# A change to a kernel

A Trainium2 kernel in raw Bass. Each change is traced through the code before it is run; then its result is given, and at the end why.

## The inputs

The reference program's inputs, by name, type and shape:

~~~text
x: float32 [32, 128, 128]
ctx_768: float32 [32, 120, 96]
g_xattn: float32 [2]
g_ffn: float32 [2]
L0_xattn_Wq: float32 [128, 128]
L0_xattn_bq: float32 [128]
L0_xattn_Wk: float32 [96, 128]
L0_xattn_bk: float32 [128]
L0_xattn_Wv: float32 [96, 128]
L0_xattn_bv: float32 [128]
L0_xattn_Wo: float32 [128, 128]
L0_xattn_bo: float32 [128]
L0_ffn_gate_w: float32 [64, 128]
L0_ffn_gate_bias: float32 [64]
L0_ffn_eg_w: float32 [64, 64, 128]
L0_ffn_eu_w: float32 [64, 64, 128]
L0_ffn_ed_w: float32 [64, 128, 64]
L0_ffn_sg_w: float32 [128, 128]
L0_ffn_su_w: float32 [128, 128]
L0_ffn_sd_w: float32 [128, 128]
L1_xattn_Wq: float32 [128, 1024]
L1_xattn_Wk: float32 [96, 1024]
L1_xattn_Wv: float32 [96, 1024]
L1_xattn_Wo: float32 [1024, 128]
L1_xattn_bo: float32 [128]
L1_ffn_g1: float32 [128]
L1_ffn_g2: float32 [128]
L1_ffn_w_down: float32 [128, 64]
L1_ffn_wq: float32 [64, 64]
L1_ffn_wk: float32 [64, 64]
L1_ffn_wv: float32 [64, 64]
L1_ffn_w_up: float32 [64, 128]
L1_ffn_router_w: float32 [128, 8]
L1_ffn_w1: float32 [8, 128, 256]
L1_ffn_w2: float32 [8, 256, 128]
L1_ffn_w3: float32 [8, 128, 256]
~~~

## The kernel

This version passes the check below. Parts that the changes do not touch are left out, as marked.

~~~python
from contextlib import ExitStack, contextmanager
import numpy as np
import concourse.bass as bass
from concourse import mybir
F32 = mybir.dt.float32
F32R = mybir.dt.float32r
F16 = mybir.dt.float16
BF16 = mybir.dt.bfloat16
I32 = mybir.dt.int32
ALU = mybir.AluOpType
ACT = mybir.ActivationFunctionType
AX = mybir.AxisListType
P = 128
NB = 32
NQ = NB // 4
D = 128
# ... lines 17 to 19 left out
HG = 4
NG = H // HG
EPS = 1e-5
CLAMP = 1e4
A_SCALE = 8 ** -0.5
C_DH = 64
E0, I0 = 64, 64
E1, I1 = 8, 256
LAT = 64
def wait(eng, sem, count):
    if isinstance(count, int) and count <= 0:
        return
    eng.wait_ge(sem, count)
@contextmanager
def stepped(eng, start, end, step):
    with eng.Fori(start // step, end // step) as k:
        yield k * step
def absent(base, k, items):
    return isinstance(base, int) and not 0 <= base + k < items
def keep_high(eng, high, x):
    return eng.tensor_copy(high.bitcast(F32R), x)
def keep_low(eng, low, x, high):
    return eng.tensor_tensor(low.bitcast(F32R), x, high, ALU.subtract)
def split_product(pe, out, w, x, start=True, stop=True):
    pe.matmul(out, w[0].bitcast(F32R), x[0].bitcast(F32R), start=start, stop=False)
    pe.matmul(out, w[1].bitcast(F32R), x[0].bitcast(F32R), start=False, stop=False)
    return pe.matmul(out, w[0].bitcast(F32R), x[1].bitcast(F32R), start=False, stop=stop)
def build(nc, x, ctxT, gx, gf, w, consts, out, stop_after=99):
    top = ExitStack()
    with top:
        def sb(name, shape, dt=F32, ctx=top):
            return ctx.enter_context(nc.sbuf_tensor(name, shape, dt))
        in_use = []
        def sem(name):
            in_use.append(nc.alloc_semaphore(name))
            return in_use[-1]
# ... lines 56 to 59 left out
        banks = top.enter_context(nc.psum_tensor("bank", [P, 8, 512], F32))
        bank = [banks[:, i, :] for i in range(8)]
        X = sb("X", [P, NB, D])
        XC = sb("XC", [P, NB, D])
        stat = sb("stat", [P, 4, NB])
        ident = sb("ident", [P, P])
        ones = sb("ones", [P, P])
        gates = sb("gates", [P, 4])
        tg = sb("tg", [P, 4])
# ... lines 69 to 72 left out
        small = {}
# ... lines 74 to 76 left out
        for name, shape in (("a_wq", [D, D]), ("a_wk", [DC, D]), ("a_wv", [DC, D]),
                            ("a_bq", [D, 1]), ("a_bk", [D, 1]), ("a_wo", [D, D]), ("a_gate", [D, E0]),
                            ("sgT", [D, D]), ("suT", [D, D]), ("sdT", [D, D]),
                            ("c_wv", [DC, H * C_DH]), ("g1", [D, 1]), ("g2", [D, 1]),
                            ("d_down", [D, 2 * LAT]), ("d_rot", [2 * LAT, 4 * P]), ("d_v", [2 * LAT, P]), ("d_up8", [D, D]), ("d_router", [D, E1])):
# ... lines 82 to 84 left out
        b_combD = nc.dram_tensor("b_comb", (E0, NB * P), F32, kind="Internal").ap()
        e_combD = nc.dram_tensor("e_comb", (E1, NB * P), F32, kind="Internal").ap()
# ... lines 87 to 89 left out
        gb0 = sb("gb0", [P, E0])
# ... lines 91 to 164 left out
        def stats(tag, bias=None, second=False, src=X, setup=None):
            s_bn = sem(tag + "_tile_stats")
            s_mv = sem(tag + "_mean_and_variance")
            s_msq = sem(tag + "_mean_squares")
            s_cen = sem(tag + "_centred")
            s_rs = sem(tag + "_rstd")
            s_exp = sem(tag + "_exponent_set")
            own = ExitStack()
            bn = sb(tag + "_bn", [P, NB, 6], ctx=own)
            mv = sb(tag + "_mv", [P, NB, 2], ctx=own)
# ... lines 175 to 241 left out
                self.s_scaled = sem(tag + "_scaled")
                self.s_turned = sem(tag + "_turned")
                self.s_xs = sem(tag + "_xs")
                self.s_used = sem(tag + "_xs_used")
            def scale(self, dve, q, u):
                wait(dve, self.s_turned, q - 1)
                dve.tensor_tensor(self.xn[u][:], XC[:, bass.ds(q * 4, 4), :],
                                  stat[:, 3, bass.ds(q * 4, 4)].unsqueeze(2).broadcast_to([P, 4, D]),
                                  ALU.mult).then_inc(self.s_scaled, 1)
            def turn(self, pe, q, u):
                pe.wait_ge(self.s_scaled, q + 1)
                wait(pe, self.s_xs, q - 1)
                for j in range(4):
                    t = pe.transpose(self.banks[u][:, j * P:(j + 1) * P], self.xn[u][:, j, :], ident[:])
                t.then_inc(self.s_turned, 1)
# ... lines 257 to 264 left out
        def quads_ahead(eng, before, body, most=2):
# ... lines 266 to 273 left out
        def over_quads(eng, body):
            body(0, 0)
            body(1, 1)
            with stepped(eng, 2, NQ, 2) as q:
                body(q, 0)
                body(q + 1, 1)
        def attend_both_ways(tag, ctx, Q, K, V, nk, wo, dst, sums=None):
# ... lines 281 to 595 left out
                def _(sp):
                    sp.dma_start(out.rearrange("b t d -> t b d"), X[:]).then_inc(s_dump, 16)
                    sp.wait_ge(s_dump, 16)
# ... lines 599 to 606 left out
        own = ExitStack()
        norm = Norm("a", own, bank[0:2])
# ... lines 609 to 625 left out
            def _(sp):
                def body(q, u):
                    wait(sp, s_v, q - 1)
                    sp.dma_start(cs[u][:], ctxT[bass.ds(q * 4, 4)].rearrange("b e t -> e b t")).then_inc(s_cs[u], 16)
                over_quads(sp, body)
# ... lines 631 to 675 left out
                def before():
                    dve.wait_ge(s_kzero, 1)
                    norm.scale(dve, 0, 0)
                    norm.scale(dve, 1, 1)
# ... lines 680 to 695 left out
        own = ExitStack()
# ... lines 697 to 701 left out
        def experts(tag, XT, combD, s_stored, wg, wu, wd, units, share, start_from_zero, YT):
# ... lines 703 to 746 left out
            with nc.Block() as block:
# ... lines 748 to 813 left out
                def _(pe):
# ... lines 815 to 824 left out
                    def pair(gr, c, wb, before, prepare=False):
                        for j in range(8):
                            n = unit(gr, c, j)
                            u = j % 4
                            x_parts = [t[:, bass.ds((c + j // 4) * 512, 512)] for t in XT]
# ... lines 830 to 860 left out
                def _(dve):
                    def add(gr, c, k):
# ... lines 863 to 869 left out
                    def pair(gr, c, wb, before, prepare=False):
                        for j in range(8):
# ... lines 872 to 881 left out
                            dve.tensor_tensor(hid[j % 2][:], gate_b[j % 4][:], gu[j % 2][:], ALU.mult).then_inc(s_p, 1)
# ... lines 883 to 893 left out
        def add_experts(tag, YT, gate, store):
# ... lines 895 to 897 left out
            s_t = sem(tag + "_turned")
            s_x = sem(tag + "_added")
            s_st = sem(tag + "_stored")
            with nc.Block() as block:
                @block.scalar
                def _(act):
                    def body(q, u):
                        wait(act, s_t, q - 1)
                        act.activation(ys[u][:], YT[:, bass.ds(q * 512, 512)], ACT.Copy,
                                       scale=gate).then_inc(s_ys, 1)
                    over_quads(act, body)
# ... lines 909 to 918 left out
                def _(dve):
                    def body(q, u):
                        dve.wait_ge(s_t, q + 1)
                        d = X[:, bass.ds(q * 4, 4), :].rearrange("p b d -> p (b d)")
                        dve.tensor_tensor(d, bank[u][:], d, ALU.add).then_inc(s_x, 1)
                    over_quads(dve, body)
                if store:
                    @block.sync
                    def _(sp):
                        def body(q, u):
                            sp.wait_ge(s_x, q + 1)
                            sp.dma_start(out[bass.ds(q * 4, 4)].rearrange("b t d -> t b d"),
                                         X[:, bass.ds(q * 4, 4), :]).then_inc(s_st, 16)
                        over_quads(sp, body)
                        sp.wait_ge(s_st, 16 * NQ)
            own.close()
        BIG = 1e30
        def pad_top(pool, t, first, total, last_sem):
# ... lines 937 to 1034 stand in the diff
                self.eng, self.s, self.n = eng, s, start
            def carried(self, i):
                self(i)
                self.eng.memset(token[:], 0.0)
            def __call__(self, i):
# ... lines 1040 to 1193 stand in the diff
        moe.close()
        renew_semaphores()
        if stop_after == 2:
            return dump()
        stats("c_stat", bias=bo1)
        att = ExitStack()
        XT = [sb(f"c_XT_{part}", [P, NB * P], ctx=att) for part in ("high", "low")]
        own = ExitStack()
        norm = Norm("cn", own, bank[0:2])
        s_xhigh = sem("cn_high")
        with nc.Block() as block:
            @block.tensor
            def _(pe):
                over_quads(pe, lambda q, u: norm.turn(pe, q, u))
            @block.scalar
            def _(act):
                def body(q, u):
                    act.wait_ge(norm.s_turned, q + 1)
                    act.activation(XT[0][:, bass.ds(q * 512, 512)].bitcast(F32R), bank[u][:], ACT.Copy).then_inc(s_xhigh, 1)
                over_quads(act, body)
            @block.vector
            def _(dve):
                def low(q, u):
                    dve.wait_ge(s_xhigh, q + 1)
                    chunk = bass.ds(q * 512, 512)
                    keep_low(dve, XT[1][:, chunk], bank[u][:], XT[0][:, chunk]).then_inc(norm.s_xs, 1)
# ... lines 1220 to 1229 left out
        own = ExitStack()
        def parts(name, shape, count=None):
# ... lines 1232 to 1237 left out
        xs = parts("c_xs", [P, P], 2)
# ... lines 1239 to 1242 left out
        shift = sb("c_shift", [P, 8, HG], ctx=own)
# ... lines 1244 to 1246 left out
        key_b, side_b, score_b, turn_b, out_b = bank[0], bank[1], bank[2:4], bank[4:6], bank[6:8]
# ... lines 1248 to 1252 left out
        s_xs = sem("c_xs_placed")
# ... lines 1254 to 1257 left out
        s_shift = sem("c_shift_ready")
# ... lines 1259 to 1274 left out
        def value_columns(t, half):
            first = t[:].rearrange("p h c -> p (h c)")[:, half * 8 * P:half * 8 * P + C_DH]
            first = first.unsqueeze(1).unsqueeze(1)
            return bass.AP(first.tensor, first.offset, [list(first.ap[0]), [2 * P, 4], [P + C_DH, 2], [1, C_DH]])
        with nc.Block() as block:
            @block.sync
            def _(sp):
                def body(b, u):
                    wait(sp, s_cl, b - 1)
                    wait(sp, s_key, b * 4 - 4)
                    sp.dma_start(cs[u][:], ctxT[b] if isinstance(b, int) else
                                 ctxT[bass.ds(b, 1)].rearrange("b e t -> e (b t)")).then_inc(s_cs[u], 16)
# ... lines 1287 to 1391 left out
            def _(act):
                act.wait_ge(s_vzero, 1)
                def slot(bb, j):
# ... lines 1395 to 1408 left out
                    if here(bb, j - 1):
# ... lines 1410 to 1414 left out
                        for h in range(HG):
                            i = act.activation(prob[k][:, h, :], score_b[g % 2][:, h * NKV:(h + 1) * NKV], ACT.Exp,
                                               bias=shift[:, k, h:h + 1], accum_out=sums[:, k, h:h + 1])
# ... lines 1418 to 1471 left out
        Z = XC
# ... lines 1473 to 1476 left out
        own = ExitStack()
        norm = Norm("d", own, bank[0:2], gain=small["g1"])
# ... lines 1479 to 1481 left out
        part = [sb(f"d_part{i}", [P, 4, 512], ctx=own) for i in range(2)]
# ... lines 1483 to 1491 left out
        with nc.Block() as block:
# ... lines 1493 to 1507 left out
            def _(pe):
# ... lines 1509 to 1519 left out
                def before():
                    norm.turn(pe, 0, 0)
                    down(0, 0)
                    pe.wait_ge(s_wl, 1)
# ... lines 1524 to 1540 left out
            def _(act):
                def latents(q, u):
                    act.wait_ge(norm.s_used, q + 1)
                    wait(act, s_v, q - 1)
                    act.activation(lat[u][:].bitcast(F32R), bank[2][:], ACT.Copy).then_inc(s_lh, 1)
                def before():
                    norm.copy(act, 0, 0)
                    latents(0, 0)
                def body(q, u, ahead):
# ... lines 1550 to 1553 left out
                    act.activation(V[:, bass.ds(q * 512, 512)], bank[3][:], ACT.Copy).then_inc(s_vcopy, 1)
                quads_ahead(act, before, body, 1)
            @block.vector
            def _(dve):
                def low_latents(q, u):
                    dve.wait_ge(s_lh, q + 1)
                    keep_low(dve, lat[u][LAT:P], bank[2][LAT:P, :], lat[u][LAT:P]).then_inc(s_lat, 1)
                def before():
                    keep_high(dve, wrot_high[:].rearrange("p k d -> p (k d)"), small["d_rot"][:]).then_inc(s_wh, 1)
                    norm.scale(dve, 0, 0)
                    norm.scale(dve, 1, 1)
                    low_latents(0, 0)
                def body(q, u, ahead):
                    wait(dve, s_sum, 2 * q - 2)
                    for k in range(4):
                        if k == 3 and ahead:
                            low_latents(q + 1, 1 - u)
                        dve.wait_ge(s_rot, 4 * q + k + 1)
                        dve.tensor_tensor(part[u][:, k, :].rearrange("p (b t) -> p b t", b=4),
                                          bank[4 + k][:].rearrange("p (b t) -> p b t", b=4),
                                          rope[:, k, :].unsqueeze(1).broadcast_to([P, 4, P]), ALU.mult).then_inc(s_part, 1)
                    if ahead == 2:
                        norm.scale(dve, q + 2, u)
                quads_ahead(dve, before, body)
        own.close()
        own = ExitStack()
# ... lines 1580 to 1651 stand in the diff
def constants():
    head = (np.arange(P) % 32) // 8
    headsel = (head[:, None] == np.arange(HG)[None, :]).astype(np.float32)
    row = np.arange(P) % 32
    maxsel = ((row < 8)[:, None] & ((row % HG)[:, None] == np.arange(HG)[None, :])).astype(np.float32)
    d = np.arange(P) % 8
    inv = (np.float32(1.0) / np.float32(10000.0) ** (np.arange(0, 4, 2, dtype=np.float32) / np.float32(4))).astype(np.float32)
    ang = (np.arange(P, dtype=np.float32)[None, :] * inv[np.minimum(d // 2, 1)][:, None]).astype(np.float32)
# ... lines 1660 to 1664 left out
    return {"ident": np.eye(P, dtype=np.float32), "headsel": headsel, "maxsel": maxsel, "rope": rope, "causal": causal, "causalT": np.ascontiguousarray(causal.T)}
def layout(i):
    t = np.ascontiguousarray
    n = {k: np.asarray(v) for k, v in i.items()}
    up8 = np.zeros((H, 8, D), np.float32)
    up8[:, 0:4] = n["L1_ffn_w_up"].reshape(H, 4, D)
# ... lines 1671 to 1696 left out
def kernel(stop_after=99, **inputs):
# ... lines 1698 to 1708 left out
    m, weights, consts = declare(main), declare(w), declare(constants())
# ... lines 1710 to 1713 left out
~~~

## The check

Each version is built for the chip and then run in the instruction-level simulator with its race detector on. The run must end, and the outputs must be finite and agree with the reference within bounds. A version can fail by a data race, a semaphore race, a deadlock, NaN or inf, wrong values, a read of memory that it has not written, or a refusal by the build. The simulator fills memory that was never written with NaN and refuses most reads of bytes that still belong to an earlier tile.

## Change 1, to the kernel above

~~~diff
--- before.py
+++ after.py
@@ -937,98 +937,193 @@
             for k in range(first, total):
                 i = pool.memset(t[:, :, k:k + 1], BIG * (k - first + 1))
             i.then_inc(last_sem, 1)
-        def route(tag, ctx, XT, combD, s_stored, norm, gateT, ne, logits_to_scores, comb):
+        def settle(tag, ctx, src, centred, gain, XT, combD, s_stored, gateT, ne, comb, scores, shared=None):
+            bn = sb(f"{tag}_bn", [P, NB, 6], ctx=ctx)
+            mv = sb(f"{tag}_mv", [P, NB, 2], ctx=ctx)
+            var = sb(f"{tag}_var", [P, NB], ctx=ctx)
+            rstd = sb(f"{tag}_rstd", [P, NB], ctx=ctx)
+            shift = sb(f"{tag}_shift", [P, NB], ctx=ctx)
+            negmean = sb(f"{tag}_negmean", [P, NB], ctx=ctx)
+            root = sb(f"{tag}_root", [P, 4], ctx=ctx)
+            xn = [sb(f"{tag}_xn{i}", [P, 4, D], ctx=ctx) for i in range(2)]
+            xs = [sb(f"{tag}_xs{i}", [P, 512], ctx=ctx) for i in range(2)]
+            width = comb[0].shape[2]
+            turns = 4 * width // P
+            stage = [sb(f"{tag}_stage{i}", [P, turns * P], ctx=ctx) for i in range(2)]
+            s_bn = sem(tag + "_tile_stats")
+            s_mv = sem(tag + "_mean_and_variance")
+            s_var = sem(tag + "_variance_ready")
+            s_root = sem(tag + "_root_set")
+            s_rs = sem(tag + "_rstd")
+            s_shift = sem(tag + "_shift_ready")
+            s_scaled = sem(tag + "_scaled")
+            s_turned = sem(tag + "_turned")
+            s_xhigh = sem(tag + "_xt_high")
+            s_xs = sem(tag + "_xs")
+            s_xt = sem(tag + "_xt_split")
             s_logit = sem(tag + "_logits")
-            s_xhigh = sem(tag + "_xt_high")
-            s_xt = sem(tag + "_xt_stored")
             s_cb = sem(tag + "_comb_ready")
             s_ct = sem(tag + "_comb_turned")
             s_cc = sem(tag + "_comb_copied")
-            width = comb[0].shape[2]
-            turns = 4 * width // P
-            stage = [sb(f"{tag}_stage{i}", [P, turns * P], ctx=ctx) for i in range(2)]
-            cbank = bank[4:6]
-            router_b = bank[2:4]
-            def comb_free(dve, q):
-                wait(dve, s_ct, q - 1)
+            turn_b = bank[0:2]
+            logits = [bank[2 + i][:, 0:4 * ne] for i in range(2)]
+            turned_comb = [bank[i][:, 0:turns * P] for i in range(2)]
+            kw = {} if gain is None else {"scale": gain[:, 0:1]}
             with nc.Block() as block:
-                dve_scores, act_scores, pool_setup = logits_to_scores(router_b, s_logit, comb_free, s_cb)
-                @block.gpsimd
-                def _(pool):
-                    pool_setup(pool)
-                    def low_tokens(q, u):
-                        pool.wait_ge(s_xhigh, q + 1)
-                        pool.wait_ge(norm.s_xs, q + 1)
-                        chunk = bass.ds(q * 512, 512)
-                        keep_low(pool, XT[1][:, chunk], norm.xs[u][:], XT[0][:, chunk]).then_inc(s_xt, 1)
-                    def body(q, u, ahead):
-                        if ahead:
-                            low_tokens(q + 1, 1 - u)
-                    quads_ahead(pool, lambda: low_tokens(0, 0), body, 1)
-                @block.tensor
-                def _(pe):
-                    def router(q, u):
-                        norm.turn(pe, q, u)
-                        pe.wait_ge(norm.s_xs, q + 1)
-                        wait(pe, s_cb, q - 1)
-                        for j in range(4):
-                            t = pe.matmul(router_b[u][:, j * ne:(j + 1) * ne], norm.xs[u][:, j * P:(j + 1) * P], gateT[:],
-                                          start=True, stop=True)
-                        t.then_inc(s_logit, 1)
-                    def turn_comb(q, u):
-                        pe.wait_ge(s_cb, q + 1)
-                        wait(pe, s_cc, q - 1)
-                        for k in range(turns):
-                            t = pe.transpose(cbank[u][:, k * P:(k + 1) * P],
-                                             comb[u][:].rearrange("p j e -> p (j e)")[:, k * P:(k + 1) * P], ident[:])
-                        t.then_inc(s_ct, 1)
-                    def body(q, u, ahead):
-                        if ahead:
-                            router(q + 1, 1 - u)
-                        turn_comb(q, u)
-                    quads_ahead(pe, lambda: router(0, 0), body, 1)
-                @block.scalar
-                def _(act):
-                    def body(q, u):
-                        act.wait_ge(norm.s_turned, q + 1)
-                        wait(act, s_xt, q - 1)
-                        wait(act, s_logit, q - 1)
-                        kw = {} if norm.gain is None else {"scale": norm.gain[:, 0:1]}
-                        act.activation(XT[0][:, bass.ds(q * 512, 512)].bitcast(F32R), norm.banks[u][:], ACT.Copy,
-                                       **kw).then_inc(s_xhigh, 1)
-                        act.activation(norm.xs[u][:], norm.banks[u][:], ACT.Copy, **kw).then_inc(norm.s_xs, 1)
-                        act_scores(act, q, u)
-                    def store_comb(q, u):
-                        act.wait_ge(s_ct, q + 1)
-                        wait(act, s_stored[u], (q - u) * 32)
-                        act.activation(stage[u][:], cbank[u][:, 0:turns * P], ACT.Copy).then_inc(s_cc, 1)
-                        act.wait_ge(s_cc, q + 1)
+                dve_scores, act_scores, pool_scores, pool_setup, s_scored = scores(logits, s_logit, s_cb)
+                @block.sync
+                def _(sp):
+                    for q in range(NQ):
+                        sp.wait_ge(s_cc, q + 1)
                         for j in range(4):
                             per = P // width
                             rows = (j % per) * width
-                            act.dma_start(combD[:, bass.ds(q * 512 + j * P, P)],
-                                          stage[u][rows:rows + ne, (j // per) * P:(j // per + 1) * P]).then_inc(s_stored[u], 16)
-                    body(0, 0)
-                    body(1, 1)
-                    with stepped(act, 2, NQ, 2) as q:
-                        store_comb(q - 2, 0)
-                        body(q, 0)
-                        store_comb(q - 1, 1)
-                        body(q + 1, 1)
-                    store_comb(NQ - 2, 0)
-                    store_comb(NQ - 1, 1)
+                            sp.dma_start(combD[:, q * 512 + j * P:q * 512 + (j + 1) * P],
+                                         stage[q % 2][rows:rows + ne, (j // per) * P:(j // per + 1) * P])\
+                                .then_inc(s_stored[q % 2], 16)
                     for k in range(2):
-                        act.wait_ge(s_stored[k], 32 * NQ)
+                        sp.wait_ge(s_stored[k], 32 * NQ)
                 @block.vector
                 def _(dve):
-                    def before():
-                        norm.scale(dve, 0, 0)
-                        norm.scale(dve, 1, 1)
-                    def body(q, u, ahead):
-                        if ahead == 2:
-                            norm.scale(dve, q + 2, u)
-                        dve_scores(dve, q, u)
-                    quads_ahead(dve, before, body)
+                    def tile_stats(q):
+                        for b in range(4 * q, 4 * q + 4):
+                            i = dve.bn_stats(bn[:, b, :], src[:, b, :])
+                        i.then_inc(s_bn, 1)
+                    def gather_stats(q):
+                        dve.wait_ge(s_bn, q + 1)
+                        for b in range(4 * q, 4 * q + 4):
+                            i = dve.bn_aggr(mv[:, b, :], bn[:, b, :])
+                        i.then_inc(s_mv, 1)
+                    def variance(q):
+                        part = slice(4 * q, 4 * q + 4)
+                        if centred:
+                            dve.wait_ge(s_mv, q + 1)
+                            dve.tensor_scalar(negmean[:, part], mv[:, part, 0], -1.0, None, ALU.mult)
+                            dve.tensor_scalar(var[:, part], mv[:, part, 1], EPS, None, ALU.add).then_inc(s_var, 1)
+                        else:
+                            dve.wait_ge(s_mv, q + 1)
+                            dve.tensor_tensor(shift[:, part], mv[:, part, 0], mv[:, part, 0], ALU.mult).then_inc(s_shift, 1)
+                    def mean_square(q):
+                        part = slice(4 * q, 4 * q + 4)
+                        if not centred:
+                            dve.wait_ge(s_shift, q + 1)
+                            dve.scalar_tensor_tensor(var[:, part], shift[:, part], EPS, mv[:, part, 1], ALU.add,
+                                                     ALU.add).then_inc(s_var, 1)
+                    for t in range(NQ + 3):
+                        if t < NQ:
+                            tile_stats(t)
+                        if 0 <= t - 1 < NQ:
+                            gather_stats(t - 1)
+                        if 0 <= t - 2 < NQ:
+                            variance(t - 2)
+                        if 0 <= t - 3 < NQ:
+                            mean_square(t - 3)
+                    dve_scores(dve)
+                @block.gpsimd
+                def _(pool):
+                    pool.memset(root[:], -0.5).then_inc(s_root, 1)
+                    pool_setup(pool)
+                    pool.wait_ge(s_root, 1)
+                    def roots(q):
+                        part = slice(4 * q, 4 * q + 4)
+                        pool.wait_ge(s_var, q + 1)
+                        pool.tensor_tensor(rstd[:, part], var[:, part], root[:], ALU.pow).then_inc(s_rs, 1)
+                        if centred:
+                            pool.wait_ge(s_rs, q + 1)
+                            pool.tensor_tensor(shift[:, part], negmean[:, part], rstd[:, part], ALU.mult).then_inc(s_shift, 1)
+                    def low_tokens(q):
+                        pool.wait_ge(s_xhigh, q + 1)
+                        pool.wait_ge(s_xs, q + 1)
+                        chunk = slice(q * 512, q * 512 + 512)
+                        keep_low(pool, XT[1][:, chunk], xs[q % 2][:], XT[0][:, chunk]).then_inc(s_xt, 1)
+                    late = NQ - 1
+                    for t in range(NQ + late):
+                        if t < NQ:
+                            roots(t)
+                        if 0 <= t - 2 < NQ:
+                            low_tokens(t - 2)
+                        pool_scores(pool, t - 3)
+                        if shared is not None:
+                            shared.gpsimd(pool, t - NQ + 2)
+                @block.scalar
+                def _(act):
+                    def scale(q):
+                        u = q % 2
+                        act.wait_ge(s_rs, q + 1)
+                        if centred:
+                            act.wait_ge(s_shift, q + 1)
+                        wait(act, s_turned, q - 1)
+                        for j in range(4):
+                            b = 4 * q + j
+                            if centred:
+                                i = act.activation(xn[u][:, j, :], src[:, b, :], ACT.Identity, scale=rstd[:, b:b + 1],
+                                                   bias=shift[:, b:b + 1])
+                            else:
+                                i = act.activation(xn[u][:, j, :], src[:, b, :], ACT.Copy, scale=rstd[:, b:b + 1])
+                        i.then_inc(s_scaled, 1)
+                    def store_tokens(q):
+                        u = q % 2
+                        act.wait_ge(s_turned, q + 1)
+                        act.activation(XT[0][:, q * 512:q * 512 + 512].bitcast(F32R), turn_b[u][:], ACT.Copy,
+                                       **kw).then_inc(s_xhigh, 1)
+                        wait(act, s_xt, q - 1)
+                        wait(act, s_logit, q - 1)
+                        act.activation(xs[u][:], turn_b[u][:], ACT.Copy, **kw).then_inc(s_xs, 1)
+                    def stage_comb(q):
+                        u = q % 2
+                        act.wait_ge(s_ct, q + 1)
+                        wait(act, s_stored[u], (q - u) * 32)
+                        act.activation(stage[u][:], turned_comb[u], ACT.Copy).then_inc(s_cc, 1)
+                    for t in range(NQ + 2):
+                        if t < NQ:
+                            scale(t)
+                        if 0 <= t - 1 < NQ:
+                            store_tokens(t - 1)
+                        if 0 <= t - 2 < NQ:
+                            act_scores(act, t - 2)
+                    for q in range(NQ + 2):
+                        if q < NQ:
+                            stage_comb(q)
+                        if shared is not None:
+                            shared.scalar(act, q)
+                @block.tensor
+                def _(pe):
+                    def turn(q):
+                        u = q % 2
+                        pe.wait_ge(s_scaled, q + 1)
+                        wait(pe, s_xs, q - 1)
+                        for j in range(4):
+                            i = pe.transpose(turn_b[u][:, j * P:(j + 1) * P], xn[u][:, j, :], ident[:])
+                        i.then_inc(s_turned, 1)
+                    def logits_of(q):
+                        u = q % 2
+                        pe.wait_ge(s_xs, q + 1)
+                        wait(pe, s_scored, q - 1)
+                        for j in range(4):
+                            i = pe.matmul(logits[u][:, j * ne:(j + 1) * ne], xs[u][:, j * P:(j + 1) * P], gateT[:],
+                                          start=True, stop=True)
+                        i.then_inc(s_logit, 1)
+                    def turn_comb(q):
+                        u = q % 2
+                        pe.wait_ge(s_cb, q + 1)
+                        pe.wait_ge(s_xs, NQ)
+                        wait(pe, s_cc, q - 1)
+                        for k in range(turns):
+                            i = pe.transpose(turned_comb[u][:, k * P:(k + 1) * P],
+                                             comb[q][:].rearrange("p j e -> p (j e)")[:, k * P:(k + 1) * P], ident[:])
+                        i.then_inc(s_ct, 1)
+                    for t in range(NQ + 1):
+                        if t < NQ:
+                            turn(t)
+                        if 0 <= t - 1 < NQ:
+                            logits_of(t - 1)
+                    for q in range(NQ + 1):
+                        if shared is not None:
+                            shared.tensor_first(pe, q, s_xt)
+                        if q < NQ:
+                            turn_comb(q)
+                        if shared is not None:
+                            shared.tensor_second(pe, q - 1)
         token = sb("token", [P, 1])
         class Chain:
             def __init__(self, eng, s, start):
@@ -1040,154 +1135,138 @@
                 i.then_inc(self.s, 1)
                 self.n = self.n + 1
                 self.eng.wait_ge(self.s, self.n)
-        stats("b_stat")
         moe = ExitStack()
         XT = [sb(f"b_XT_{part}", [P, NB * P], ctx=moe) for part in ("high", "low")]
         YT = sb("b_YT", [P, NB * P], ctx=moe)
         s_stored = [sem(f"b_comb_stored{i}") for i in range(2)]
         own = ExitStack()
-        norm = Norm("b", own, bank[0:2])
         G0 = 8
-        sig = [sb(f"b_sig{i}", [P, 4, E0], ctx=own) for i in range(2)]
-        sc = sb("b_sc", [P, 4, E0], ctx=own)
+        sc = [sb(f"b_sc{i}", [P, 4, E0], ctx=own) for i in range(NQ)]
         gs = sb("b_gs", [P, 4, G0 + 4], ctx=own)
         gr_ = sb("b_gr", [P, 4, G0 + 4], ctx=own)
         g8 = sb("b_g8", [P, 4, 8], ctx=own)
         ms = sb("b_ms", [P, 4, E0 + 2], ctx=own)
         mr = sb("b_mr", [P, 4, E0 + 2], ctx=own)
         m8 = sb("b_m8", [P, 4, 8], ctx=own)
-        cw = [sb(f"b_cw{i}", [P, 4, E0], ctx=own) for i in range(2)]
-        ssum = sb("b_ssum", [P, 4], ctx=own)
+        cw = [sb(f"b_cw{i}", [P, 4, E0], ctx=own) for i in range(NQ)]
+        ssum = sb("b_ssum", [P, NQ, 4], ctx=own)
         s_sig = sem("b_sigmoid")
+        s_sc = sem("b_biased")
         s_bv = sem("b_route_steps")
+        s_rc = sem("b_recip")
         s_pad = sem("b_padded")
-        B_STEPS = 12
-        def b_scores(router_b, s_logit, comb_free, s_cb):
-            def dve_scores(dve, q, u):
-                chain = Chain(dve, s_bv, q * B_STEPS)
-                if isinstance(q, int) and q == 0:
-                    dve.wait_ge(s_pad, 2)
-                dve.wait_ge(s_sig, q + 1)
-                chain(dve.tensor_tensor(sc[:], sig[u][:], gb0[:].unsqueeze(1).broadcast_to([P, 4, E0]), ALU.add))
-                chain.carried(dve.tensor_reduce(gs[:, :, 0:G0], sc[:].rearrange("p j (g e) -> p j g e", g=G0), AX.X, ALU.max))
-                for j in range(4):
-                    i = dve.max(g8[:, j, :], gs[:, j, :])
-                chain.carried(i)
-                for j in range(4):
-                    i = dve.match_replace(gr_[:, j, :], g8[:, j, :], gs[:, j, :], -BIG)
-                chain(i)
-                chain(dve.tensor_tensor(gr_[:, :, 0:G0], gr_[:, :, 0:G0], gs[:, :, 0:G0], ALU.not_equal))
-                chain.carried(dve.tensor_tensor(ms[:, :, 0:E0].rearrange("p j (g e) -> p j g e", g=G0),
-                                        sc[:].rearrange("p j (g e) -> p j g e", g=G0),
-                                        gr_[:, :, 0:G0].unsqueeze(3).broadcast_to([P, 4, G0, E0 // G0]), ALU.mult))
-                for j in range(4):
-                    i = dve.max(m8[:, j, :], ms[:, j, :])
-                chain.carried(i)
-                for j in range(4):
-                    i = dve.match_replace(mr[:, j, :], m8[:, j, :], ms[:, j, :], -BIG)
-                chain(i)
-                comb_free(dve, q)
-                chain(dve.tensor_tensor(cw[u][:], mr[:, :, 0:E0], ms[:, :, 0:E0], ALU.not_equal))
-                chain(dve.tensor_tensor(cw[u][:], cw[u][:], ms[:, :, 0:E0], ALU.mult))
-                chain(dve.tensor_reduce(ssum[:], cw[u][:], AX.X, ALU.add))
-                chain(dve.tensor_scalar(ssum[:], ssum[:], 1e-8, None, ALU.add))
-                dve.reciprocal(ssum[:], ssum[:]).then_inc(s_rc, 1)
-                dve.wait_ge(s_rc, q + 1)
-                dve.tensor_tensor(cw[u][:], cw[u][:], ssum[:].unsqueeze(2).broadcast_to([P, 4, E0]), ALU.mult).then_inc(s_cb, 1)
-            def act_scores(act, q, u):
+        def b_scores(logits, s_logit, s_cb):
+            def dve_scores(dve):
+                chain = Chain(dve, s_bv, 0)
+                dve.wait_ge(s_pad, 2)
+                for q in range(NQ):
+                    dve.wait_ge(s_sc, q + 1)
+                    chain.carried(dve.tensor_reduce(gs[:, :, 0:G0], sc[q][:].rearrange("p j (g e) -> p j g e", g=G0),
+                                                    AX.X, ALU.max))
+                    for j in range(4):
+                        i = dve.max(g8[:, j, :], gs[:, j, :])
+                    chain.carried(i)
+                    for j in range(4):
+                        i = dve.match_replace(gr_[:, j, :], g8[:, j, :], gs[:, j, :], -BIG)
+                    chain(i)
+                    chain(dve.tensor_tensor(gr_[:, :, 0:G0], gr_[:, :, 0:G0], gs[:, :, 0:G0], ALU.not_equal))
+                    chain.carried(dve.tensor_tensor(ms[:, :, 0:E0].rearrange("p j (g e) -> p j g e", g=G0),
+                                                    sc[q][:].rearrange("p j (g e) -> p j g e", g=G0),
+                                                    gr_[:, :, 0:G0].unsqueeze(3).broadcast_to([P, 4, G0, E0 // G0]), ALU.mult))
+                    for j in range(4):
+                        i = dve.max(m8[:, j, :], ms[:, j, :])
+                    chain.carried(i)
+                    for j in range(4):
+                        i = dve.match_replace(mr[:, j, :], m8[:, j, :], ms[:, j, :], -BIG)
+                    chain(i)
+                    chain(dve.scalar_tensor_tensor(cw[q][:], mr[:, :, 0:E0], -BIG, ms[:, :, 0:E0], ALU.is_equal, ALU.mult))
+                    chain(dve.tensor_reduce(ssum[:, q, :], cw[q][:], AX.X, ALU.add))
+                    chain(dve.tensor_scalar(ssum[:, q, :], ssum[:, q, :], 1e-8, None, ALU.add))
+                    dve.reciprocal(ssum[:, q, :], ssum[:, q, :]).then_inc(s_rc, 1)
+            def act_scores(act, q):
                 act.wait_ge(s_logit, q + 1)
-                wait(act, s_bv, (q - 2) * B_STEPS + 1)
-                act.activation(sig[u][:].rearrange("p j e -> p (j e)"), router_b[u][:, 0:4 * E0],
-                               ACT.Sigmoid).then_inc(s_sig, 1)
+                act.activation(sc[q][:].rearrange("p j e -> p (j e)"), logits[q % 2], ACT.Sigmoid).then_inc(s_sig, 1)
+            def pool_scores(pool, q):
+                if 0 <= q < NQ:
+                    pool.wait_ge(s_sig, q + 1)
+                    pool.tensor_tensor(sc[q][:], sc[q][:], gb0[:].unsqueeze(1).broadcast_to([P, 4, E0]), ALU.add).then_inc(s_sc, 1)
+                if 0 <= q - 2 < NQ:
+                    k = q - 2
+                    pool.wait_ge(s_rc, k + 1)
+                    pool.tensor_tensor(cw[k][:], cw[k][:], ssum[:, k, :].unsqueeze(2).broadcast_to([P, 4, E0]),
+                                       ALU.mult).then_inc(s_cb, 1)
             def pool_setup(pool):
                 pad_top(pool, gs, G0, G0 + 4, s_pad)
                 pad_top(pool, ms, E0, E0 + 2, s_pad)
-            return dve_scores, act_scores, pool_setup
-        s_rc = sem("b_recip")
-        route("b_route", own, XT, b_combD, s_stored, norm, small["a_gate"], E0, b_scores, cw)
-        own.close()
-        own = ExitStack()
-        s_silu_t = [sb(f"sh_silu{i}", [P, 512], ctx=own) for i in range(2)]
-        s_hid = [sb(f"sh_hid{i}", [P, 512], ctx=own) for i in range(2)]
-        s_hid_high = [sb(f"sh_hid_high{i}", [P, 512], ctx=own) for i in range(2)]
-        s_hid_low = [sb(f"sh_hid_low{i}", [P, 512], ctx=own) for i in range(2)]
+            return dve_scores, act_scores, pool_scores, pool_setup, s_sig
+        sh_gate = [sb(f"sh_gate{i}", [P, 512], ctx=own) for i in range(2)]
+        sh_up = [sb(f"sh_up{i}", [P, 512], ctx=own) for i in range(2)]
+        sh_high = [sb(f"sh_hid_high{i}", [P, 512], ctx=own) for i in range(2)]
+        sh_low = [sb(f"sh_hid_low{i}", [P, 512], ctx=own) for i in range(2)]
         sh_w = [[sb(f"sh_w{i}_{part}", [P, P], ctx=own) for part in ("high", "low")] for i in range(3)]
         s_swh = sem("sh_weights_high")
         s_swl = sem("sh_weights_split")
+        s_gu = sem("sh_gate_up")
+        s_sil = sem("sh_gate_up_stored")
         s_shp = sem("sh_product")
-        s_shhh = sem("sh_hidden_high")
-        s_sg = sem("sh_gate_up")
-        s_ss = sem("sh_silu_done")
-        s_shh = sem("sh_hidden")
+        s_shh = sem("sh_hidden_high")
+        s_shl = sem("sh_hidden_split")
         s_sd = sem("sh_down")
         s_sy = sem("sh_copied")
-        with nc.Block() as block:
-            @block.gpsimd
-            def _(pool):
-                for k, name in enumerate(("sgT", "suT", "sdT")):
-                    pool.wait_ge(s_swh, k + 1)
-                    keep_low(pool, sh_w[k][1][:], small[name][:], sh_w[k][0][:]).then_inc(s_swl, 1)
-                def body(q, u):
-                    pool.wait_ge(s_shhh, q + 1)
-                    wait(pool, s_sd, q - 1)
-                    keep_low(pool, s_hid_low[u][:], s_hid[u][:], s_hid_high[u][:]).then_inc(s_shh, 1)
-                over_quads(pool, body)
-            @block.tensor
-            def _(pe):
-                def first(q, u):
-                    wait(pe, s_shp, q - 1)
-                    x_parts = [t[:, bass.ds(q * 512, 512)] for t in XT]
-                    split_product(pe, bank[u][:], [t[:] for t in sh_w[0]], x_parts)
-                    split_product(pe, bank[2 + u][:], [t[:] for t in sh_w[1]], x_parts).then_inc(s_sg, 1)
-                def second(q, u):
-                    pe.wait_ge(s_shh, q + 1)
-                    wait(pe, s_sy, q - 1)
-                    split_product(pe, bank[4 + u][:], [t[:] for t in sh_w[2]],
-                                  (s_hid_high[u][:], s_hid_low[u][:])).then_inc(s_sd, 1)
-                pe.wait_ge(s_swl, 3)
-                first(0, 0)
-                first(1, 1)
-                first(2, 0)
-                second(0, 0)
-                first(3, 1)
-                second(1, 1)
-                with stepped(pe, 4, NQ, 2) as q:
-                    first(q, 0)
-                    second(q - 2, 0)
-                    first(q + 1, 1)
-                    second(q - 1, 1)
-                second(NQ - 2, 0)
-                second(NQ - 1, 1)
-            @block.scalar
-            def _(act):
-                def body(q, u):
-                    act.wait_ge(s_sg, q + 1)
-                    wait(act, s_shp, q - 1)
-                    act.activation(s_silu_t[u][:], bank[u][:], ACT.Silu).then_inc(s_ss, 1)
-                over_quads(act, body)
-            @block.vector
-            def _(dve):
-                for k, name in enumerate(("sgT", "suT", "sdT")):
-                    keep_high(dve, sh_w[k][0][:], small[name][:]).then_inc(s_swh, 1)
-                def body(q, u):
-                    dve.wait_ge(s_ss, q + 1)
-                    wait(dve, s_shh, q - 1)
-                    dve.tensor_tensor(s_hid[u][:], bank[2 + u][:], s_silu_t[u][:], ALU.mult).then_inc(s_shp, 1)
-                    dve.wait_ge(s_shp, q + 1)
-                    wait(dve, s_sd, q - 1)
-                    keep_high(dve, s_hid_high[u][:], s_hid[u][:]).then_inc(s_shhh, 1)
-                def store(q, u):
-                    dve.wait_ge(s_sd, q + 1)
-                    dve.tensor_copy(YT[:, bass.ds(q * 512, 512)], bank[4 + u][:]).then_inc(s_sy, 1)
-                body(0, 0)
-                body(1, 1)
-                with stepped(dve, 2, NQ, 2) as q:
-                    body(q, 0)
-                    store(q - 2, 0)
-                    body(q + 1, 1)
-                    store(q - 1, 1)
-                store(NQ - 2, 0)
-                store(NQ - 1, 1)
+        class Shared:
+            weights = [small[name] for name in ("sgT", "suT", "sdT")]
+            gate_b, up_b, down_b = bank[4], bank[5], bank[6:8]
+            @classmethod
+            def gpsimd(cls, pool, t):
+                if t == -1:
+                    for k in range(3):
+                        keep_high(pool, sh_w[k][0][:], cls.weights[k][:]).then_inc(s_swh, 1)
+                        pool.wait_ge(s_swh, k + 1)
+                        keep_low(pool, sh_w[k][1][:], cls.weights[k][:], sh_w[k][0][:]).then_inc(s_swl, 1)
+                if 0 <= t < NQ:
+                    u = t % 2
+                    pool.wait_ge(s_sil, t + 1)
+                    pool.tensor_tensor(sh_up[u][:], sh_up[u][:], sh_gate[u][:], ALU.mult).then_inc(s_shp, 1)
+                if 0 <= t - 1 < NQ:
+                    u = (t - 1) % 2
+                    pool.wait_ge(s_shh, t)
+                    keep_low(pool, sh_low[u][:], sh_up[u][:], sh_high[u][:]).then_inc(s_shl, 1)
+            @classmethod
+            def tensor_first(cls, pe, q, s_xt):
+                if not 0 <= q < NQ:
+                    return
+                if q == 0:
+                    pe.wait_ge(s_swl, 3)
+                pe.wait_ge(s_xt, q + 1)
+                wait(pe, s_sil, q)
+                x_parts = [t[:, q * 512:q * 512 + 512] for t in XT]
+                split_product(pe, cls.gate_b[:], [t[:] for t in sh_w[0]], x_parts)
+                split_product(pe, cls.up_b[:], [t[:] for t in sh_w[1]], x_parts).then_inc(s_gu, 1)
+            @classmethod
+            def tensor_second(cls, pe, q):
+                if not 0 <= q < NQ:
+                    return
+                u = q % 2
+                pe.wait_ge(s_shl, q + 1)
+                wait(pe, s_sy, q - 1)
+                split_product(pe, cls.down_b[u][:], [t[:] for t in sh_w[2]], (sh_high[u][:], sh_low[u][:])).then_inc(s_sd, 1)
+            @classmethod
+            def scalar(cls, act, t):
+                if t < NQ:
+                    u = t % 2
+                    act.wait_ge(s_gu, t + 1)
+                    wait(act, s_sd, t - 1)
+                    act.activation(sh_gate[u][:], cls.gate_b[:], ACT.Silu)
+                    act.activation(sh_up[u][:], cls.up_b[:], ACT.Copy).then_inc(s_sil, 1)
+                if 0 <= t - 1 < NQ:
+                    u = (t - 1) % 2
+                    act.wait_ge(s_shp, t)
+                    act.activation(sh_high[u][:].bitcast(F32R), sh_up[u][:], ACT.Copy).then_inc(s_shh, 1)
+                if 0 <= t - 2 < NQ:
+                    u = (t - 2) % 2
+                    act.wait_ge(s_sd, t - 1)
+                    act.activation(YT[:, (t - 2) * 512:(t - 1) * 512], cls.down_b[u][:], ACT.Copy).then_inc(s_sy, 1)
+        settle("b_route", own, X, True, None, XT, b_combD, s_stored, small["a_gate"], E0, cw, b_scores, Shared)
         own.close()
         experts("b_moe", XT, b_combD, s_stored, w["b_wgT"], w["b_wuT"], w["b_wdT"], E0 * I0 // P, 1, False, YT)
         add_experts("b_add", YT, tg[:, 2:3], False)
@@ -1580,72 +1659,76 @@
         attend_both_ways("dt", own, QT, KT, V, P, small["d_up8"], Z)
         own.close()
         att.close()
-        stats("e_stat", src=XC)
         moe = ExitStack()
         XT = [sb(f"e_XT_{part}", [P, NB * P], ctx=moe) for part in ("high", "low")]
         YT = sb("e_YT", [P, NB * P], ctx=moe)
         s_stored = [sem(f"e_comb_stored{i}") for i in range(2)]
         own = ExitStack()
-        norm = Norm("e", own, bank[0:2], gain=small["g2"])
         ex = [sb(f"e_exp{i}", [P, 4, E1], ctx=own) for i in range(2)]
         lg = [sb(f"e_logit{i}", [P, 4, E1], ctx=own) for i in range(2)]
         mx = sb("e_max", [P, 4], ctx=own)
         pr = sb("e_probs", [P, 4, E1 + 6], ctx=own)
         pm = sb("e_matched", [P, 4, E1 + 6], ctx=own)
         p8 = sb("e_p8", [P, 4, 8], ctx=own)
-        ew = [sb(f"e_w{i}", [P, 4, 32], ctx=own) for i in range(2)]
+        ew = [sb(f"e_w{i}", [P, 4, 32], ctx=own) for i in range(NQ)]
         es = sb("e_sum", [P, 4], ctx=own)
         s_lg = sem("e_shifted")
         s_ex = sem("e_exp_done")
         s_mx = sem("e_max_ready")
         s_ev = sem("e_route_steps")
         s_epad = sem("e_padded")
-        E_STEPS = 9
-        def e_scores(router_b, s_logit, comb_free, s_cb):
-            def dve_scores(dve, q, u):
-                if isinstance(q, int) and q == 0:
-                    dve.wait_ge(s_epad, 1)
-                dve.wait_ge(s_logit, q + 1)
-                logits = router_b[u][:, 0:4 * E1].rearrange("p (j e) -> p j e", j=4)
-                dve.tensor_reduce(mx[:], logits, AX.X, ALU.max).then_inc(s_mx, 1)
-                dve.wait_ge(s_mx, q + 1)
-                dve.tensor_tensor(lg[u][:], logits, mx[:].unsqueeze(2).broadcast_to([P, 4, E1]),
-                                  ALU.subtract).then_inc(s_lg, 1)
-                chain = Chain(dve, s_ev, q * E_STEPS)
-                dve.wait_ge(s_ex, q + 1)
-                chain(dve.tensor_reduce(es[:], ex[u][:], AX.X, ALU.add))
-                chain(dve.reciprocal(es[:], es[:]))
-                chain.carried(dve.tensor_tensor(pr[:, :, 0:E1], ex[u][:], es[:].unsqueeze(2).broadcast_to([P, 4, E1]), ALU.mult))
-                for j in range(4):
-                    i = dve.max(p8[:, j, :], pr[:, j, :])
-                chain.carried(i)
-                for j in range(4):
-                    i = dve.match_replace(pm[:, j, :], p8[:, j, :], pr[:, j, :], -BIG)
-                chain(i)
-                comb_free(dve, q)
-                chain(dve.tensor_tensor(ew[u][:, :, 0:E1], pm[:, :, 0:E1], pr[:, :, 0:E1], ALU.not_equal))
-                chain(dve.tensor_tensor(ew[u][:, :, 0:E1], ew[u][:, :, 0:E1], pr[:, :, 0:E1], ALU.mult))
-                chain(dve.tensor_reduce(es[:], ew[u][:, :, 0:E1], AX.X, ALU.add))
-                chain(dve.reciprocal(es[:], es[:]))
-                dve.tensor_tensor(ew[u][:, :, 0:E1], ew[u][:, :, 0:E1], es[:].unsqueeze(2).broadcast_to([P, 4, E1]), ALU.mult).then_inc(s_cb, 1)
-            def act_scores(act, q, u):
+        s_res = sem("e_residual")
+        E_STEPS = 8
+        def e_scores(logits, s_logit, s_cb):
+            def dve_scores(dve):
+                chain = Chain(dve, s_ev, 0)
+                def shifted(q):
+                    dve.wait_ge(s_logit, q + 1)
+                    l = logits[q % 2].rearrange("p (j e) -> p j e", j=4)
+                    dve.tensor_reduce(mx[:], l, AX.X, ALU.max).then_inc(s_mx, 1)
+                    dve.wait_ge(s_mx, q + 1)
+                    wait(dve, s_ex, q - 1)
+                    dve.tensor_tensor(lg[q % 2][:], l, mx[:].unsqueeze(2).broadcast_to([P, 4, E1]),
+                                      ALU.subtract).then_inc(s_lg, 1)
+                dve.wait_ge(s_epad, 1)
+                shifted(0)
+                for q in range(NQ):
+                    if q + 1 < NQ:
+                        shifted(q + 1)
+                    w = ew[q][:, :, 0:E1]
+                    dve.wait_ge(s_ex, q + 1)
+                    chain(dve.tensor_reduce(es[:], ex[q % 2][:], AX.X, ALU.add))
+                    chain(dve.reciprocal(es[:], es[:]))
+                    chain.carried(dve.tensor_tensor(pr[:, :, 0:E1], ex[q % 2][:], es[:].unsqueeze(2).broadcast_to([P, 4, E1]), ALU.mult))
+                    for j in range(4):
+                        i = dve.max(p8[:, j, :], pr[:, j, :])
+                    chain.carried(i)
+                    for j in range(4):
+                        i = dve.match_replace(pm[:, j, :], p8[:, j, :], pr[:, j, :], -BIG)
+                    chain(i)
+                    chain(dve.scalar_tensor_tensor(w, pm[:, :, 0:E1], -BIG, pr[:, :, 0:E1], ALU.is_equal, ALU.mult))
+                    chain(dve.tensor_reduce(es[:], w, AX.X, ALU.add))
+                    chain(dve.reciprocal(es[:], es[:]))
+                    dve.tensor_tensor(w, w, es[:].unsqueeze(2).broadcast_to([P, 4, E1]), ALU.mult).then_inc(s_cb, 1)
+            def act_scores(act, q):
                 act.wait_ge(s_lg, q + 1)
                 wait(act, s_ev, (q - 2) * E_STEPS + 3)
-                act.activation(ex[u][:], lg[u][:], ACT.Exp).then_inc(s_ex, 1)
+                act.activation(ex[q % 2][:], lg[q % 2][:], ACT.Exp).then_inc(s_ex, 1)
+                act.activation(Z[:, 4 * q:4 * q + 4, :], Z[:, 4 * q:4 * q + 4, :], ACT.Copy, scale=tg[:, 3:4]).then_inc(s_res, 1)
+            def pool_scores(pool, q):
+                if 0 <= q < NQ:
+                    part = slice(4 * q, 4 * q + 4)
+                    pool.wait_ge(s_res, q + 1)
+                    pool.tensor_tensor(X[:, part, :].rearrange("p b d -> p (b d)"),
+                                       X[:, part, :].rearrange("p b d -> p (b d)"), Z[:, part, :].rearrange("p b d -> p (b d)"),
+                                       ALU.add)
             def pool_setup(pool):
-                for u in range(2):
-                    pool.memset(ew[u][:], 0.0)
+                for q in range(NQ):
+                    pool.memset(ew[q][:], 0.0)
                 pad_top(pool, pr, E1, E1 + 6, s_epad)
-            return dve_scores, act_scores, pool_setup
-        route("e_route", own, XT, e_combD, s_stored, norm, small["d_router"], E1, e_scores, ew)
+            return dve_scores, act_scores, pool_scores, pool_setup, s_lg
+        settle("e_route", own, XC, False, small["g2"], XT, e_combD, s_stored, small["d_router"], E1, ew, e_scores)
         own.close()
-        s_res = sem("e_residual")
-        with nc.Block() as block:
-            @block.vector
-            def _(dve):
-                dve.scalar_tensor_tensor(X[:].rearrange("p b d -> p (b d)"), Z[:].rearrange("p b d -> p (b d)"),
-                                         tg[:, 3:4], X[:].rearrange("p b d -> p (b d)"), ALU.mult,
-                                         ALU.add).then_inc(s_res, 1)
         experts("e_moe", XT, e_combD, s_stored, w["e_wg"], w["e_wu"], w["e_wd"], E1 * I1 // P, I1 // P, True, YT)
         add_experts("e_add", YT, tg[:, 3:4], True)
         moe.close()
~~~

### Trace

1. The diff, hunk by hunk.
   - Hunk 1 removes `route` and adds `settle`. This merges statistics, scaling, turning, router logits, comb turning and the comb store into one block. It touches `bn`, `mv`, `var`, `rstd`, `shift`, `negmean`, `root`, `xn`, `xs`, `stage`, banks 0-3, `s_stored`, and new semaphores including `s_var`, `s_rs` and `s_scored`. It also calls the hooks of `shared`.
   - Hunk 2 removes `stats("b_stat")`, makes `sc` and `cw` NQ deep, and splits scoring over DVE, ACT and Pool. The shared expert moves into `class Shared`, using banks 4-7, `sh_gate`, `sh_up`, `sh_high`, `sh_low` and `sh_w`.
   - Hunk 3 removes `stats("e_stat")`, makes `ew` NQ deep, changes E_STEPS from 9 to 8, and moves the residual into `act_scores` and `pool_scores`.

2. Constants: `NB = 32`, so `NQ = NB // 4` = 8. In the b phase `late = NQ - 1` = 7, and Pool runs `range(NQ + late)`, t = 0..14.

3. Do the statistics supply the roots? DVE runs t = 0..10 and finishes all eight groups before `dve_scores(dve)`. For q = 0, `s_bn` reaches 1, `s_mv` 1, then `s_var` 1; for q = 7 `s_var` reaches 8. Nothing in this part of the DVE stream waits on another engine. `negmean` is issued before the `var` op that carries the increment, and the PSUM page of the Trainium skill gives VectorE a strict FIFO queue. Pool's `roots(q)` therefore has its inputs. `root` is written by Pool's memset and waited for by `s_root` before use. Closed.

4. Do PE and ACT interlock on tokens? For q = 0, `scale(0)` waits `s_rs` 1 and `s_shift` 1, then `turn(0)` raises `s_turned` to 1, and `store_tokens(0)` raises `s_xhigh` and `s_xs` to 1. For q = 4, `turn(4)` waits `s_xs` 3, which is `store_tokens(2)` at ACT t = 3, before `scale(4)`. `logits_of(4)` needs `s_xs` 5 and `s_sig` 3; the latter is `act_scores(2)` at ACT t = 4, ahead of `store_tokens(4)` at t = 5. `turned_comb` reuses banks 0-1 only after `pe.wait_ge(s_xs, NQ)`, so their last token reads have ended. These edges have no cycle, provided that `s_rs` keeps advancing.

5. Store counts: each q gives four DMAs of 16, or 64, on `s_stored[q % 2]`. `stage_comb(2)` waits (2-0)*32 = 64 and `stage_comb(7)` waits (7-1)*32 = 192, exactly three earlier groups of the same parity. The sync stream ends at 256 = 4*64. The next DMA on that semaphore needs `s_cc`, so no later increment can fill the count early.

6. Now Pool in the b phase, by hand. Its loop body is `roots(t)`, `low_tokens(t - 2)`, `pool_scores(pool, t - 3)`, `shared.gpsimd(pool, t - NQ + 2)`.
   - t = 0: `roots(0)`; shared argument -6, nothing.
   - t = 5: `roots(5)`, `low_tokens(3)`, `pool_scores(2)` with k = 0; shared argument -1, so the weights are split. It writes `sh_w[k][0]`, waits `s_swh` k+1, then writes `sh_w[k][1]`. The sources are SBUF weights, with no PSUM operand.
   - t = 6: `roots(6)` raises `s_rs` to 7, then `low_tokens(4)` and `pool_scores(3)`; the shared argument is 6 - 8 + 2 = 0.
   - t = 7 would start with `roots(7)`, which makes `s_rs` 8.

7. Who satisfies the wait at Pool t = 6? With argument 0, `if 0 <= t < NQ` holds and Pool executes `pool.wait_ge(s_sil, t + 1)`, which is `s_sil` >= 1. The only printed increment of `s_sil` is in `Shared.scalar`: `act.activation(sh_up[u][:], cls.up_b[:], ACT.Copy).then_inc(s_sil, 1)`. ACT reaches it only from its second loop, `for q in range(NQ + 2)`, after `stage_comb(0)`.

8. Can ACT get to that second loop while Pool stands there? Its first loop is `for t in range(NQ + 2)`, and every trip t < 8 calls `scale(t)`. At t = 7, `scale(7)` executes `act.wait_ge(s_rs, q + 1)`, which is `s_rs` >= 8. Pool has raised `s_rs` only to 7. Because `roots(7)` lies in Pool trip t = 7, behind the wait on `s_sil`, neither can move.
   The cycle is: Pool t = 6 waits for `s_sil` 1; ACT `scale(7)` waits for `s_rs` 8; `s_rs` 8 is later in Pool's own stream. Each sequencer reads its instructions in order, so a later instruction cannot rescue an earlier wait. The argument depends on no timing.

9. Could `s_sil` or `s_rs` already hold a larger value? Both come from new `sem(...)` calls for this phase, and no other engine in the diff increments either. `s_rs` gets one increment per `roots` call. Nothing supplies the missing counts. PE offers no way round: `tensor_first` can raise only `s_gu`, and PE first needs `turn(7)`, blocked on `s_scaled` 8.

10. Do earlier places fail before that point? `keep_high` on Pool is an fp32 SBUF copy into an F32R view; the GPSIMD page of the Trainium skill lists `tensor_copy` among its operations. `ALU.pow` on Pool uses SBUF operands of equal shape [P,4]. New b space is about 48 KiB beside the 48 KiB of `XT` and `YT` and 32 KiB of `X` and `XC`; the other tensors are partly left out, so no exact total can be formed, but nothing points past the limit.
    In `dve_scores`, every b step up to the sum is chained, `sc[q]` is read after `s_sc`, and `cw[q]` has its own slot per q.

11. The e phase, briefly. `shared` is None, so the Pool cycle is absent there. The chained calls are reduce, reciprocal, product, max, match_replace, combine, reduce, reciprocal: 8, equal to E_STEPS. ACT's wait `(q - 2) * 8 + 3` covers the last read of `ex[q % 2]`, by the product. `Z` is overwritten at ACT t = q+2, after the same engine's `scale(q)` read and after `s_lg` shows that the scaled tokens were consumed. This phase adds no earlier failure.

12. Weighing: the fault certain on every schedule is the Pool-ACT cycle in the b phase, at Pool trip 6 and ACT trip 7. Steps 3 to 5 show the streams advancing normally before it, and step 10 finds no refusal or prior race. The forecast is that the run stops in `settle("b_route", ...)` with Pool waiting on `s_sil` and ACT on `s_rs`.

Verdict before the run: it deadlocks (chance of passing: 3 in 100).

### Result

The version deadlocked.

~~~text
DeadlockException: Deadlock detected!
simulate(): machine quiescent with 20 timeline(s) still parked — deadlock:
  core 0 I-2805: parked on SemWait { wait: SyncWait { sync_type: semaphore, id: 191, ant_name: Some("b_route_comb_copied"), wait_mode: sem_ge_imm, wait_value: Some(1), wait_reg: None }, receive_overhead_ns: 0 }
  core 0 I-3098: parked on SemWait { wait: SyncWait { sync_type: semaphore, id: 164, ant_name: Some("b_biased"), wait_mode: sem_ge_imm, wait_value: Some(5), wait_reg: None }, receive_overhead_ns: 7 }
  core 0 I-3324: parked on SemWait { wait: SyncWait { sync_type: semaphore, id: 171, ant_name: Some("sh_gate_up_stored"), wait_mode: sem_ge_imm, wait_value: Some(1), wait_reg: None }, receive_overhead_ns: 35 }
[cut]
~~~

## Trying a fix

Steps 6 to 8 found it. The message's `sh_gate_up_stored` count 1 is the `s_sil` wait of Pool trip 6; `b_biased` count 5 is DVE waiting for `pool_scores(4)` in trip 7. The shared argument must reach 0 after `roots(7)`, and still reach NQ.

~~~diff
--- before.py
+++ after.py
@@ -1037,5 +1037,5 @@
                         chunk = slice(q * 512, q * 512 + 512)
                         keep_low(pool, XT[1][:, chunk], xs[q % 2][:], XT[0][:, chunk]).then_inc(s_xt, 1)
-                    late = NQ - 1
+                    late = NQ
                     for t in range(NQ + late):
                         if t < NQ:
@@ -1045,5 +1045,5 @@
                         pool_scores(pool, t - 3)
                         if shared is not None:
-                            shared.gpsimd(pool, t - NQ + 2)
+                            shared.gpsimd(pool, t - NQ + 1)
                 @block.scalar
                 def _(act):
~~~

Pool trip 7 now issues `roots(7)` and `low_tokens(5)` before it waits for `s_sil` 1; ACT's `store_tokens(7)` needs only `s_xt` 6, so its first loop ends. `s_cb` 1 comes in trip 5 and `s_swl` 3 in trip 6. The loop of 16 trips reaches argument 8, the last `keep_low`. No space or count changes. The risk is a race or wrong value later, hidden until now in the merged blocks. Chance of passing: 80 in 100.

The patched version failed with a data race.

~~~text
RaceCondition: Single-core race (core 0)
WRITE(e_max) without proper synchronization with prior op READ(e_max) which is DVE instruction #2484, but this WRITE is only synchronized with DVE instructions through #2483.
Prior Instruction I-15635 : DVE TensorTensor wait:S[e_max_ready]>=1 out=[dt.float32@e_logit0_set:[[32, 128], [1, 32]]] in=[dt.float32@bank_set+1024:[[4096, 128], [1, 32]], dt.float32@e_max_set:[[4, 128], [1, 4], [0, 8]]] op=AluOpType.subtract  update:S[e_shifted]++1
Current Instruction I-15637 : DVE TensorReduce wait:S[e_route_logits]>=2 out=[dt.float32@e_max_set:[[4, 128], [1, 4]]] in=[dt.float32@bank_set+1536:[[4096, 128], [8, 4], [1, 8]]] op=AluOpType.max axis=AxisListType.X  update:S[e_max_ready]++1
~~~

### A second try, on top of the first

The first fault is gone; another, which it hid, now shows in the e phase. I-15635 is the subtract of `shifted(0)`, which reads `mx`; I-15637 is the reduce of `shifted(1)`, which overwrites it after waiting only for `s_logit` 2. The old loop waited for `s_ex` q+1 between them; the change pulled `shifted(q + 1)` ahead of that wait. `s_lg` reaches q once the previous subtract ends, so the reduce must wait for `s_lg` q. `es` has the same slip: the last product of quad 6 reads it and the first reduce of quad 7 writes it. Earlier quads pass a fresh `s_mx` wait in `shifted(q + 1)`, which the last trip skips, and `s_ex` 8 follows from a subtract issued before that product. Waiting for `s_cb` q covers it.

~~~diff
--- before.py
+++ after.py
@@ -1686,4 +1686,5 @@
                     dve.wait_ge(s_logit, q + 1)
                     l = logits[q % 2].rearrange("p (j e) -> p j e", j=4)
+                    wait(dve, s_lg, q)
                     dve.tensor_reduce(mx[:], l, AX.X, ALU.max).then_inc(s_mx, 1)
                     dve.wait_ge(s_mx, q + 1)
@@ -1698,4 +1699,5 @@
                     w = ew[q][:, :, 0:E1]
                     dve.wait_ge(s_ex, q + 1)
+                    wait(dve, s_cb, q)
                     chain(dve.tensor_reduce(es[:], ex[q % 2][:], AX.X, ALU.add))
                     chain(dve.reciprocal(es[:], es[:]))
~~~

Both waits name increments that DVE issued earlier in its own stream: `s_lg` is q before `shifted(q)` and `s_cb` is q before quad q. Neither can deadlock, and the next increment of each semaphore comes after its wait. `pr`, `pm` and `p8` are covered by `chain`, and `lg` by `s_ex`. The remaining risk is the end of the e phase, where Pool adds into `X` without an increment, and the experts that follow. Chance of passing: 84 in 100.

The patched version passed the check.

The patched version passed, though not on a chip. Both parts cure, at the price of a Pool trip and of shared-expert work one trip later. No run showed the `es` race or tested its wait alone; in quads 1 to 6 that wait adds no order beyond the `s_mx` wait. The `s_lg` wait is likewise needed only in `shifted(1)`: from `shifted(2)` on, the chain's waits of the trip before already stand between the subtract and the reduce. In the first forecast, "needs only `s_xt` 6" is false: `store_tokens(7)` also waits for `s_turned` 8 and `s_logit` 6.

## Why change 1 failed

Each engine takes its own stream in order, so no increment that a wait needs may stand behind another wait that depends on it. Before the change the shared expert had a block of its own after `route`, so its waits could not hold back the routing.

A chip would hang as well: the Trainium skill's page on debugging hangs names unsatisfiable semaphore waits as a cause.

The second rule is the race detector's: here a write over `mx` or `es` needs a wait or an explicit drain that covers its last read, even though one engine does both. The old `e_scores` had such waits for `mx` in `s_ex` and the chain behind it. For `es`, each new quad first waited for a fresh `s_mx`.

The trace in hindsight. The forecast was right, and steps 6 to 8 decided it.

Step 1 is wrong to list `s_scored` as a new semaphore: it is only a name for the `s_sig` or `s_lg` that `scores` returns, and both existed before. Step 4's proviso is too narrow, since `store_tokens` also needs `s_xt` to advance. Neither slip changes the forecast. Step 10's "about 48 KiB" is rough: the new b tensors add up to 50,512 bytes, 49.3 KiB. The runs reached the e phase and the patched version passed, so the build's space and operand doubts are settled.

Step 8 left out a second edge: `store_tokens(7)` needs `s_xt` >= 6, which the failing order gives only in Pool trip 7, with `low_tokens(5)`. The patched version waits for `s_sil` in that trip after it, so the edge is met. Step 11 checked `ex` and `Z` but not `mx` or `es`; the run after the first try showed the race on `mx`.

To carry over. When blocks are merged into one software-pipelined stream per engine, take each wait of the newly merged work and list every count its producer must first receive. Check that those which the waiting engine issues itself stand ahead of the wait in its stream, and that those of other engines depend on nothing behind it. When a step is moved a trip ahead, check also that each write over a reused buffer is still behind a wait that covers the buffer's last read, in the first and the last trip too.
